# A change to a kernel

A Trainium2 kernel in raw Bass. Each change is traced through the code before it is run; then its result is given, and at the end why.

## The inputs

From the reference program:

~~~python
kernel_name = 'mk_prb_d1_jaxref_r4_0ad9c4'
_drawn_inputs = setup_inputs
def setup_inputs(seed: int=0):
    np.random.seed(seed)
    _w = jnp.asarray
    def _L0_attn_setup():
        import jax, jax.numpy as jnp
        import numpy as np
        NUM_HEADS = 16
        PHI = 1.6180339887
        STRIDE = 4
        LOCAL = 8
        def _strided_allowed(S):
            i = jnp.arange(S)[:, None]
            j = jnp.arange(S)[None, :]
            return (j % STRIDE == 0) | (jnp.abs(i - j) <= LOCAL)
        key = jax.random.key(seed)
        ks = jax.random.split(key, 6)
        B, S, H = (2, 512, 256)
        scale = H ** (-0.5)
        x = jax.random.normal(ks[0], (B, S, H), jnp.float32)
        q_w = jax.random.normal(ks[1], (H, H), jnp.float32) * scale
        k_w = jax.random.normal(ks[2], (H, H), jnp.float32) * scale
        v_w = jax.random.normal(ks[3], (H, H), jnp.float32) * scale
        o_w = jax.random.normal(ks[4], (H, H), jnp.float32) * scale
        o_b = jax.random.normal(ks[5], (H,), jnp.float32) * 0.01
        unity_scale = jnp.asarray(PHI, jnp.float32)
        return {'x': x, 'q_w': q_w, 'k_w': k_w, 'v_w': v_w, 'o_w': o_w, 'o_b': o_b, 'unity_scale': unity_scale}
    _L0_attn_in = _L0_attn_setup()
    def _L0_ffn_setup():
        import jax, jax.numpy as jnp
        import numpy as np
        FP8_MAX = 448.0
        key = jax.random.key(seed)
        k_x, k_w, k_b = jax.random.split(key, 3)
        B, S, IN, OUT = (4, 2048, 256, 256)
        x = jax.random.normal(k_x, (B, S, IN), dtype=jnp.float32)
        w_fp32 = jax.random.normal(k_w, (OUT, IN), dtype=jnp.float32)
        weight_fp8 = w_fp32.astype(jnp.float8_e4m3fn).astype(jnp.float32)
        bias = jax.random.normal(k_b, (OUT,), dtype=jnp.float32)
        input_scale = jnp.ones((1,), dtype=jnp.float32)
        weight_scale = jnp.ones((1,), dtype=jnp.float32)
        return {'x': x, 'weight_fp8': weight_fp8, 'bias': bias, 'input_scale': input_scale, 'weight_scale': weight_scale}
    _L0_ffn_in = _L0_ffn_setup()
    _d = {'L0_attn_x': _L0_attn_in['x'], 'L0_attn_q_w': _L0_attn_in['q_w'], 'L0_attn_k_w': _L0_attn_in['k_w'], 'L0_attn_v_w': _L0_attn_in['v_w'], 'L0_attn_o_w': _L0_attn_in['o_w'], 'L0_attn_o_b': _L0_attn_in['o_b'], 'L0_attn_unity_scale': _L0_attn_in['unity_scale'], 'L0_ffn_weight_fp8': _L0_ffn_in['weight_fp8'], 'L0_ffn_bias': _L0_ffn_in['bias'], 'L0_ffn_input_scale': _L0_ffn_in['input_scale'], 'L0_ffn_weight_scale': _L0_ffn_in['weight_scale']}
    _x0 = _d['L0_attn_x']
    _d['L0_attn_x'] = jax.random.normal(jax.random.fold_in(jax.random.key(seed), 1), (4, 2048, 256), dtype=_x0.dtype)
    del _x0
    return _d
def setup_inputs(seed=0):
    import zlib
    import numpy as np
    out = dict(_drawn_inputs(seed))
    spreads = {}
    factors = {'L0_attn_q_w': 8.0,
     'L0_attn_k_w': 8.0,
     'L0_attn_v_w': 8.0,
     'L0_attn_o_w': 8.0,
     'L0_attn_o_b': 200.0,
     'L0_ffn_bias': 3.561}
    for name, (base, spread) in spreads.items():
        noise = np.random.default_rng([zlib.crc32(name.encode()), seed]).standard_normal(out[name].shape)
        drawn = base * np.exp(spread * noise) if base else spread * noise
        out[name] = jnp.asarray(drawn.astype(out[name].dtype))
    for name, factor in factors.items():
        out[name] = (out[name] * factor).astype(out[name].dtype)
    return out
~~~

## The kernel

This version passes the check below. Parts that the changes do not touch are left out, as marked.

~~~python
from contextlib import ExitStack
import concourse.bass as bass
from concourse import mybir
F32 = mybir.dt.float32
BF16 = mybir.dt.bfloat16
F16 = mybir.dt.float16
I32 = mybir.dt.int32
ALU = mybir.AluOpType
ACT = mybir.ActivationFunctionType
AX_X = mybir.AxisListType.X
B, S, H = 4, 2048, 256
NH, D = 16, 16
P = 128
KC = H // P
CH = 512
TT = CH // P
CPB = S // CH
G, HG = 4, 4
NIT = B * G
STEPS = NIT * CPB
STRIDE, LOCAL = 4, 8
NS = S // STRIDE
WIN = (P + 2 * LOCAL) // STRIDE * (STRIDE - 1)
WSTEP = P // STRIDE * (STRIDE - 1)
WPAD = LOCAL // STRIDE * (STRIDE - 1)
PARTS = 3
KR = 6 * D
KM = KR + PARTS
UNIT = NS + WIN
KTAIL = 32
QSLOTS = 4
K_PARTS = (0, 1, 2, 0, 1, 0)
Q_PARTS = (0, 0, 0, 1, 1, 2)
VW = 2 * D
EPS = 1e-5
FP8_MAX = 448.0
FP8_MIN_NORMAL = 2.0 ** -6
ROUND = 1.5 * 2.0 ** 20
BIG = 1e30
MASKS = 3
def chunks(eng, body):
    for n in range(-1, 3):
        body(0, n)
    with eng.Fori(0, B - 2) as j:
        for n in range(3, 3 + CPB):
            body(j, n)
    for n in range(B * CPB - CPB - 1, B * CPB):
        body(0, n)
def load_k(eng, dram, k_op, loaded, it, rows=range(len(K_PARTS))):
# ... lines 50 to 57 left out
def part_project(nc, io, dram, keep):
    with ExitStack() as ctx:
        def sb(name, shape, dt=F32):
            return ctx.enter_context(nc.sbuf_tensor(name, shape, dt))
        def sem(name):
            return ctx.enter_context(nc.semaphore(name))
        ps = ctx.enter_context(nc.psum_tensor("ps_project", [P, 8, CH], F32))
# ... lines 65 to 96 left out
        rest_loaded = sem("rest_loaded")
        masks_ready = sem("masks_ready")
        ones_set = sem("first_ones_set")
# ... lines 100 to 130 left out
        base = keep["base"].rearrange("p (c t) f -> p c (t f)", t=TT)
        x_in = keep["base"].rearrange("p (c t) f -> p c t f", t=TT)
        spare = keep["base"].rearrange("p t f -> p (t f)")[:, (B - 1) * S // P * H:]
        key_mask_f = spare[:, 0:MASKS * CH].rearrange("p (m n) -> p m n", m=MASKS)
        max_mask_f = spare[:, MASKS * CH:MASKS * (CH + UNIT)].rearrange("p (m n) -> p m n", m=MASKS)
        zeros = spare[0:NIT, -LOCAL * HG * VW // 2:]
        block = ctx.enter_context(nc.Block())
        def half(j, n):
            return CPB // 2 * j + n // 2
        @block.sync
        def _(sp):
            sp.dma_start(x_in[:, 0], x_rows[0]).then_inc(x_loaded[0], 16)
            sp.dma_start(unity[:, 0:1], io["unity"].partition_broadcast(P)).then_inc(unity_loaded, 16)
            sp.dma_start(scales[:, 0:1], io["input_scale"].partition_broadcast(P)).then_inc(scales_loaded, 16)
            sp.dma_start(scales[:, 1:2], io["weight_scale"].partition_broadcast(P)).then_inc(scales_loaded, 16)
            sp.dma_start(bias[:], io["ffn_bias"].partition_broadcast(P)).then_inc(scales_loaded, 16)
            sp.dma_start(bias_o[:], io["o_b"].partition_broadcast(P)).then_inc(scales_loaded, 16)
            sp.dma_start(keep["ident"][:], io["ident"]).then_inc(ident_loaded, 16)
            sp.dma_start(x_in[:, 1], x_rows[1]).then_inc(x_loaded[1], 16)
            sp.dma_start(wq[:], io["q_w"].rearrange("(k p) f -> p k f", p=P)).then_inc(wq_loaded, 16)
            for w, name in ((wk, "k_w"), (wv, "v_w")):
                sp.dma_start(w[:], io[name].rearrange("(k p) f -> p k f", p=P)).then_inc(w_loaded, 16)
            sp.dma_start(w8[:], io["w8T"].rearrange("(k p) f -> p k f", p=P)).then_inc(w8_loaded, 16)
            sp.dma_start(max_mask_f, io["max_mask"].rearrange("m p n -> p m n")).then_inc(rest_loaded, 16)
            sp.dma_start(key_mask_f, io["key_mask"].rearrange("m p n -> p m n")).then_inc(rest_loaded, 16)
            sp.dma_start(keep["wo"][:], io["o_w"].rearrange("(k p) f -> p k f", p=P)).then_inc(rest_loaded, 16)
            sp.wait_ge(zeros_set, 1)
            for edge in (0, LOCAL + S):
                for half_edge in range(2):
                    rows = slice(edge + half_edge * LOCAL // 2, edge + (half_edge + 1) * LOCAL // 2)
                    sp.dma_start(dram["v"][:, rows, :].rearrange("i t w -> i (t w)"), zeros).then_inc(pads_stored, 16)
            def body(j, n):
                c = CPB * j + n
                if not (isinstance(c, int) and c + 3 > B * CPB - 1):
                    sp.wait_ge(xn_ready, c + 2)
                    if isinstance(c, int) and c == 2:
                        sp.wait_ge(masks_ready, 3)
                        sp.wait_ge(pads_stored, 16 * 4)
                    sp.dma_start(x_in[:, c + 3], x_rows[c + 3]).then_inc(x_loaded[(n + 1) % 2], 16)
                if isinstance(c, int) and c < 0:
                    return
                b4, cq, k = (j + n // CPB) * G, n % CPB, n % 2
                pair = (j + n // CPB) * KC
                ns = CH // STRIDE
                for w, part in ((0, 0), (0, 1), (1, 0), (0, 2), (1, 1), (None, None), (1, 2)):
                    if w is None:
                        sp.wait_ge(v_copied, c + 1)
                        for t in range(TT):
                            row = LOCAL + cq * CH + t * P
                            sp.dma_start(dram["v"][bass.ds(b4, G), row:row + P, :].rearrange("g p w -> p g w"),
                                         v_sb[:, k, t].rearrange("p (g h) w -> p g (h w)", g=G)).then_inc(v_stored[k], 16)
                        continue
                    sp.wait_ge((hi_ready, mid_ready, lo_ready)[part], 2 * c + w + 1)
                    spans = [(cq * ns, 0, ns), (NS + cq * (CH - ns), ns, CH)] if w else [(cq * CH, 0, CH)]
                    pairs = dram["qk"][w][part].rearrange("(m u) r s -> m (u r) s", u=2)
                    for to, a, e in spans:
                        sp.dma_start(
                            pairs[bass.ds(pair, KC), :, to:to + e - a].rearrange("m r s -> r m s"),
                            qk_parts[:, k, w, part, :, a:e]).then_inc(qk_stored[k], 16)
                if isinstance(c, int) and c == B * CPB - CPB:
                    for par in range(2):
                        sp.wait_ge(qk_stored[par], 16 * 9 * half(j, n))
                    load_k(sp, dram, keep["k_op"], keep["k_loaded"][0], 0)
                    load_q(sp, dram, keep["q_op"], keep["q_loaded"][0], 0, 0, 0)
            chunks(sp, body)
            sp.wait_ge(pads_stored, 16 * 4)
            for k in range(2):
                sp.wait_ge(qk_stored[k], 16 * 9 * B * CPB // 2)
                sp.wait_ge(v_stored[k], 16 * TT * B * CPB // 2)
        @block.gpsimd
        def _(pool):
            nc.gpsimd.memset(zeros, 0.0).then_inc(zeros_set, 1)
            nc.gpsimd.memset(v_sb[:, 0, :, :, D:VW], 1.0).then_inc(v_set, 1)
            nc.gpsimd.memset(v_sb[:, 1, :, :, D:VW], 1.0).then_inc(v_set, 1)
            def body(j, n):
                c = CPB * j + n
                k = n % 2
                if isinstance(c, int) and c < 0:
                    return
                pool.wait_ge(power_ready, c + 1)
                if not (isinstance(c, int) and c < 1):
                    pool.wait_ge(f_ready, c)
                    pool.wait_ge(lo_ready, 2 * c)
                nc.gpsimd.tensor_tensor(quant[:], quant[:], power[:], ALU.add).then_inc(sum_ready, 1)
                pool.wait_ge(sum_ready, c + 1)
                pool.wait_ge(hi_ready, 2 * c + 1)
                nc.gpsimd.tensor_tensor(y8[:, k], quant[:], power[:], ALU.subtract).then_inc(y8_ready, 1)
                if isinstance(c, int) and c == 1:
                    pool.wait_ge(y8_ready, 2)
                    nc.gpsimd.memset(keep["k_op"][KR:KM, 0:HG * S], -1.0).then_inc(ones_set, 1)
                    pool.wait_ge(ones_set, 1)
                if isinstance(c, int) and c == 0:
                    pool.wait_ge(rest_loaded, 16 * 3)
                    nc.gpsimd.tensor_copy(keep["max_mask"][:], max_mask_f).then_inc(masks_ready, 1)
                    nc.gpsimd.tensor_copy(keep["key_mask"][:], key_mask_f).then_inc(masks_ready, 1)
                    nc.gpsimd.tensor_copy(keep["ident_bf"][:], keep["ident"][:]).then_inc(masks_ready, 1)
                    pool.wait_ge(masks_ready, 3)
                    pool.wait_ge(pads_stored, 16 * 4)
            chunks(pool, body)
        @block.scalar
# ... lines 231 to 236 left out
            def body(j, n):
                c = CPB * j + n
                k = n % 2
                main = not (isinstance(c, int) and c < 0)
                ahead = not (isinstance(c, int) and c + 1 > B * CPB - 1)
                if main:
                    act.wait_ge(q_ready, c + 1)
                    if not (isinstance(c, int) and c < 2):
                        act.wait_ge(qk_stored[k], 16 * 9 * half(j, n))
                    nc.scalar.activation(qk_parts[:, k, 0, 0], ps_q, ACT.Copy).then_inc(hi_ready, 1)
                if ahead:
                    act.wait_ge(t_ready, c + 2)
                    if not (isinstance(c, int) and c < 1):
                        act.wait_ge(v_ready, c)
                        act.wait_ge(scaled_ready, c)
                    nc.scalar.activation(xnT[:, (n + 1) % 2], ps_t, ACT.Copy).then_inc(xnT_ready, 1)
                if main:
                    act.wait_ge(rest_ready, 2 * c + 1)
                    nc.scalar.activation(qk_parts[:, k, 0, 1], rest[:, 0], ACT.Copy).then_inc(mid_ready, 1)
                if ahead:
                    if not main:
                        act.wait_ge(bias_ready, 4)
                    else:
                        act.wait_ge(y8_ready, c + 1)
                    act.wait_ge(xnT_ready, c + 2)
                    nc.scalar.activation(quant[:], xnT[:, (n + 1) % 2], ACT.Copy,
                                         scale=scales[:, 2:3]).then_inc(scaled_ready, 1)
                deviation(j, n, 2)
                if main:
                    act.wait_ge(k_ready, c + 1)
                    nc.scalar.activation(qk_parts[:, k, 1, 0], ps_k, ACT.Copy).then_inc(hi_ready, 1)
                    act.wait_ge(rest_ready, 2 * c + 2)
                    nc.scalar.activation(qk_parts[:, k, 1, 1], rest[:, 1], ACT.Copy).then_inc(mid_ready, 1)
                    act.wait_ge(v_ready, c + 1)
                    if isinstance(c, int) and c == 0:
                        act.wait_ge(v_set, 2)
                    if not (isinstance(c, int) and c < 2):
                        act.wait_ge(v_stored[k], 16 * TT * half(j, n))
                    nc.scalar.activation(
                        v_sb[:, k].rearrange("p t h w -> p (t h) w")[:, :, 0:D],
                        ps_v.rearrange("p a (t w) -> p (a t) w", w=D), ACT.Copy).then_inc(v_copied, 1)
# ... lines 278 to 362 left out
            def body(j, n):
                c, k = CPB * j + n, n % 2
                main = not (isinstance(c, int) and c < 0)
                if main and not (isinstance(c, int) and c < 1):
                    add_linear(c - 1)
                row_stats(j, n + 2)
                if main:
                    cut(c, k, 0)
                variance(j, n + 2)
                fp8_power(j, n + 1)
                if isinstance(c, int) and c == -1:
                    prepare_linear()
                deviation(j, n + 2)
                if main:
                    cut(c, k, 1)
                    low_part(c, k, 0)
                normalise(j, n + 2)
                if main:
                    low_part(c, k, 1)
# ... lines 382 to 461 left out
ROUNDS = NS // P + 1
ENTRIES = ROUNDS * HG + 1
S_BANKS = 3
OUTS = 3
FIRST, LAST = -2, STEPS + 2
def entries(s):
    out = []
    for r in range(ROUNDS - 1):
        if r == 1 and -1 <= s and s + 1 < STEPS:
            out.append(("negmax",))
        if 0 <= s < STEPS:
            out += [("far", r, h) for h in range(HG // 2)]
            out += [("near", h) for h in range(HG) if max(h, 1) == r]
            out += [("far", r, h) for h in range(HG // 2, HG)]
    return out
def part_attend(nc, dram, keep, out):
    class Step:
        def __init__(self, j, n):
            self.j, self.n = j, n
        def at(self, d=0):
            return 2 * CPB * self.j + self.n + d
        def exists(self, d=0):
            return not isinstance(self.at(d), int) or 0 <= self.at(d) < STEPS
        def queries(self, d=0):
            return (self.n + d) % CPB
        def slot(self, d=0):
            return (self.n + d) % QSLOTS
        def iteration(self, d=0):
            return 2 * self.j + (self.n + d) // CPB
        def parity(self, d=0):
            return (self.n + d) // CPB % 2
        def half_iteration(self, d=0):
            return self.j + (self.n + d) // CPB // 2
        def entries(self):
            return entries(self.n)
# ... lines 497 to 500 left out
        def entry(self, kind, d=0):
            return self.begun(d) + entries(self.n + d).index(kind) + 1
        def bank(self, kind):
            return (1 + self.entries().index(kind)) % S_BANKS if self.n >= 0 else 0
# ... lines 505 to 517 left out
    with ExitStack() as ctx:
        def sb(name, shape, dt=F32):
            return ctx.enter_context(nc.sbuf_tensor(name, shape, dt))
        def sem(name):
            return ctx.enter_context(nc.semaphore(name))
        ps = ctx.enter_context(nc.psum_tensor("ps_attend", [P, 8, CH], F32))
        ps_s = [ps[:, i] for i in range(S_BANKS)]
        ps_u = [ps[:, S_BANKS + 2 * i:S_BANKS + 2 * i + 2].rearrange("p a k -> p (a k)") for i in range(2)]
        ps_o = ps[:, S_BANKS + 4]
        q_op = keep["q_op"]
        k_op = [keep["k_op"], sb("k_op1", [P, HG * S + KTAIL], BF16)]
# ... lines 529 to 534 left out
        negmax = sb("negmax", [P, 2, PARTS, HG, TT], BF16)
        negmax_rows = sb("negmax_rows", [PARTS * HG * TT, 2, P], BF16)
# ... lines 537 to 539 left out
        tails_set = sem("tails_set")
        ones_set = sem("ones_set")
# ... lines 542 to 549 left out
        u_used = sem("u_used")
        peak_chain = sem("peak_chain")
        negmax_ready = sem("negmax_ready")
        negmax_stored = sem("negmax_stored")
        negmax_loaded = sem("negmax_loaded")
        sums_stored = sem("sums_stored")
        sums_loaded = sem("sums_loaded")
# ... lines 557 to 570 left out
        def load_heads(eng, b, n, i):
            rows = dram["attn"][bass.ds(b * G + 2 * i, 2), :, n * CH:(n + 1) * CH].rearrange(
                "g (h r) s -> (g h) r s", r=VW)
            eng.dma_start(heads[:, n, i], rows[:, 0:D]).then_inc(heads_loaded[n], 16)
        block = ctx.enter_context(nc.Block())
        def window(h, tile):
            return h * S + NS - WPAD + WSTEP * tile
        @block.gpsimd
        def _(pool):
            for par in range(2):
                nc.gpsimd.memset(k_op[par][:, HG * S:], 0.0).then_inc(tails_set, 1)
            pool.wait_ge(tails_set, 2)
            nc.gpsimd.memset(k_op[1][KR:KM, 0:HG * S], -1.0).then_inc(ones_set, 1)
            pool.wait_ge(ones_set, 1)
            def add_bias(c):
                rows = base[:, c].rearrange("p (t f) -> p t f", t=TT)
                nc.gpsimd.tensor_tensor(rows, rows, keep["bias"][:].unsqueeze(1).broadcast_to([P, TT, H]),
                                        ALU.add).then_inc(bias_added, 1)
            def body(st):
                if st.exists(-3):
                    rows = out_rows[:, (st.n - 3) % OUTS]
                    pool.wait_ge(negmax_ready, min(st.at(1), STEPS))
                    pool.wait_ge(shares_loaded, 16 * st.at(-2))
                    nc.gpsimd.tensor_tensor(rows, rows, share_rows[:], ALU.mult).then_inc(attn_ready, 1)
                if st.exists(2):
                    if st.exists(-3):
                        pool.wait_ge(attn_ready, st.at(-2))
                    pool.wait_ge(u_used, st.units() + HG * TT)
                    done, parts, top = 3 * st.at(2), negmax[:, st.n % 2], peak[:, st.n % 2]
                    nc.gpsimd.tensor_copy(parts[:, 0], top).then_inc(peak_chain, 1)
                    pool.wait_ge(peak_chain, done + 1)
                    nc.gpsimd.tensor_tensor(peak_rest[:], top, parts[:, 0], ALU.subtract).then_inc(peak_chain, 1)
                    pool.wait_ge(peak_chain, done + 2)
                    nc.gpsimd.tensor_copy(parts[:, 1], peak_rest[:]).then_inc(peak_chain, 1)
                    pool.wait_ge(peak_chain, done + 3)
                    nc.gpsimd.tensor_tensor(parts[:, 2], peak_rest[:], parts[:, 1],
                                            ALU.subtract).then_inc(negmax_ready, 1)
                if st.exists() and st.n % G == 1:
                    add_bias(st.n // G)
            unrolled(body)
        @block.sync
        def _(sp):
            def load_v(it, par, windows=range(-1, STRIDE - 1)):
                v = dram["v"][it]
                for r in windows:
# ... lines 616 to 618 left out
                    else:
                        to = v_op[par][r:WIN:STRIDE - 1, NS // P:, :]
                        src = bass.AP(tensor=v.tensor, offset=v.offset + (1 + r) * HG * VW,
                                      ap=[[STRIDE * HG * VW, WIN // 3], [P * HG * VW, S // P], [1, HG * VW]])
                    sp.dma_start(to, src).then_inc(v_loaded[par], 16)
            load_v(0, 0)
            def load_piece(st, piece):
                place, it, par = st.queries(), st.iteration(CPB), st.parity(CPB)
                if not st.exists() or not st.exists(CPB - place):
                    return
# ... lines 629 to 637 left out
            def body(st):
                if st.n >= 1:
                    sp.wait_ge(s_ready, st.begun())
                if st.exists(3):
                    load_q(sp, dram, q_op, q_loaded[st.slot(3)], st.iteration(3), st.queries(3), st.slot(3))
                elif st.at(3) < STEPS + CPB:
                    if st.at(3) == STEPS:
                        for k in range(OUTS):
                            sp.wait_ge(attn_stored[k], 16 * len(range(k, G * CPB, OUTS)))
                    for i in range(KC):
                        load_heads(sp, 0, st.slot(3), i)
                load_piece(st, 0)
                if st.exists(-3):
                    sp.wait_ge(attn_ready, st.at(-2))
                    cols = slice(st.queries(-3) * CH, (st.queries(-3) + 1) * CH)
                    sp.dma_start(dram["attn"][st.iteration(-3), :, cols], out_rows[:, (st.n - 3) % OUTS]
                                 ).then_inc(attn_stored[(st.n - 3) % OUTS], 16)
                if st.exists(-2):
                    sp.wait_ge(shares_ready, st.at(-1))
                    sp.dma_start(dram["shares"].rearrange("h (p w) -> (h p) w", w=HG * CH // P), shares[:]
                                 ).then_inc(shares_stored, 16)
                if st.exists(-1):
                    sp.wait_ge(out_copied, st.at())
                    sp.dma_start(dram["sums"], out_rows[D::VW, (st.n - 1) % OUTS]).then_inc(sums_stored, 16)
                load_piece(st, 1)
                if st.exists(-2):
                    sp.wait_ge(shares_stored, 16 * st.at(-1))
                    sp.dma_start(share_rows[:], dram["shares"].unsqueeze(1).broadcast_to([HG, VW, CH])
                                 ).then_inc(shares_loaded, 16)
                if st.exists(-1):
                    sp.wait_ge(sums_stored, 16 * st.at())
                    sp.dma_start(sums[:], dram["sums"].rearrange("h (p w) -> (h p) w", w=HG * CH // P)
                                 ).then_inc(sums_loaded, 16)
# ... lines 671 to 677 left out
        def _(act):
            def copy_out(st):
                act.wait_ge(pv_done, ROUNDS * st.at())
                if st.exists(-1 - OUTS):
                    act.wait_ge(attn_stored[(st.n - 1) % OUTS], 16 * ((st.n - 1) // OUTS))
                nc.scalar.activation(out_rows[:, (st.n - 1) % OUTS], ps_o, ACT.Copy).then_inc(out_copied, 1)
            def store_negmax(st):
                par = st.n % 2
                act.wait_ge(s_used, st.entry(("negmax",)))
                act.dma_start(dram["negmax"][par].rearrange("a (k q) -> (a k) q", q=P),
                              negmax_rows[:, par]).then_inc(negmax_stored, 16)
            def load_negmax(st):
                act.wait_ge(negmax_stored, 16 * st.at(2))
                act.dma_start(q_op[KR:KM, st.slot(1)].rearrange("a h s -> a (h s)"),
                              dram["negmax"][st.n % 2]).then_inc(negmax_loaded, 16)
            def body(st):
                todo = st.entries()
                for kind in todo:
                    act.wait_ge(s_ready, st.entry(kind))
                    if kind[0] == "negmax":
                        if st.n >= 1:
                            act.wait_ge(negmax_stored, 16 * st.at())
                        ins = nc.scalar.activation(negmax_rows[:, st.n % 2],
                                                   ps_s[st.bank(kind)][0:PARTS * HG * TT, 0:P], ACT.Copy)
                    elif kind[0] == "far":
                        r, h = kind[1:]
                        if h == 0 and st.n >= 1:
                            act.wait_ge(pv_done, ROUNDS * st.at(-1) + r + 1)
                        ins = nc.scalar.activation(probs[:, r, h], ps_s[st.bank(kind)], ACT.Exp)
                    else:
                        h = kind[1]
                        if h == 0 and st.n >= 1:
                            act.wait_ge(pv_done, ROUNDS * st.at())
                        ins = nc.scalar.activation(probs[0:WIN, ROUNDS - 1, h], ps_s[st.bank(kind)][0:WIN], ACT.Exp)
                    ins.then_inc(s_used, 1)
                    if kind == ("far", 1, 1) and st.n >= 1:
                        copy_out(st)
                    if ("negmax",) in todo:
                        if kind == ("far", 1, 1) or st.n == -1:
                            store_negmax(st)
                        if kind == ("far", 2, 1) or st.n == -1:
                            load_negmax(st)
                if st.n == STEPS:
                    copy_out(st)
            unrolled(body)
# ... lines 723 to 737 left out
        def _(dve):
            def body(st):
                def turn_sums():
                    dve.wait_ge(sums_loaded, 16 * st.at(-1))
                    if st.exists(-3):
                        dve.wait_ge(shares_stored, 16 * st.at(-2))
                    nc.vector.reciprocal(shares[:], sums[:]).then_inc(shares_ready, 1)
                if st.exists(-2) and not st.exists(2):
                    turn_sums()
                for i in range(HG * TT if st.exists(2) else 0):
                    if i == HG and st.exists(-2):
                        turn_sums()
                    tile, h = i // HG, i % HG
                    mask = {0: 0, S // P - 1: 2}.get(st.queries(2) * TT + tile, 1)
                    dve.wait_ge(u_ready, st.units() + i + 1)
                    nc.vector.tensor_tensor_reduce(masked[:, i % 2], ps_u[i % 2][:, 0:UNIT], keep["max_mask"][:, mask], 1.0,
                                                   -3e38, ALU.add, ALU.max,
                                                   peak[:, st.n % 2, h, tile:tile + 1]).then_inc(u_used, 1)
            unrolled(body)
            dve.wait_ge(bias_added, B * CPB)
            with dve.Fori(0, B) as j:
                for n in range(CPB):
                    c = CPB * j + n
                    dve.wait_ge(y_ready, c + 1)
                    nc.vector.tensor_tensor(base[:, c], ps_y[n].rearrange("p a f -> p (a f)"), base[:, c],
                                            ALU.add).then_inc(total_ready, 1)
        @block.tensor
        def _(pe):
            def score(st, kind):
                q, k, bank = q_op[0:KM, st.slot()], k_op[st.parity()], ps_s[st.bank(kind)]
                if kind == ("far", 0, 0):
                    pe.wait_ge(negmax_loaded, 16 * st.at(1))
                    if st.n == 1:
                        pe.wait_ge(ones_set, 1)
                if not (st.n <= 0 and st.entry(kind) <= S_BANKS):
                    pe.wait_ge(s_used, st.entry(kind) - S_BANKS)
                if kind[0] == "negmax":
                    pe.wait_ge(negmax_ready, st.at(2))
                    parts = negmax[:, (st.n + 1) % 2].rearrange("p a h t -> p (a h t)")
                    ins = nc.tensor.matmul(bank[0:PARTS * HG * TT, 0:P], parts, keep["ident_bf"][:], start=True, stop=True)
                elif kind[0] == "far":
                    r, h = kind[1:]
                    ins = nc.tensor.matmul(bank, k[0:KM, h * S + r * P:h * S + (r + 1) * P], q[:, h],
                                           start=True, stop=True)
                else:
                    h = kind[1]
                    mask = {0: 0, CPB - 1: 2}.get(st.queries(), 1)
                    nc.tensor.matmul(bank, keep["ident_bf"][:], keep["key_mask"][:, mask], start=True, stop=False)
                    for t in range(TT):
                        at = window(h, st.queries() * TT + t)
                        ins = nc.tensor.matmul(bank[:, t * P:(t + 1) * P], k[0:KM, at:at + P],
                                               q[:, h, t * P:(t + 1) * P], start=False, stop=(t == TT - 1))
                ins.then_inc(s_ready, 1)
            def unit(st, tile, h):
                i = tile * HG + h
                q, k = q_op[0:KR, st.slot(2)], k_op[st.parity(2)]
                if i == 0:
                    pe.wait_ge(q_loaded[st.slot(2)], 16 * len(Q_PARTS) * (st.iteration(2) + 1))
                    if st.queries(2) == 0:
                        pe.wait_ge(k_loaded[st.parity(2)], 16 * len(K_PARTS) * (st.half_iteration(2) + 1))
                if i >= 2 or st.n > FIRST:
                    pe.wait_ge(u_used, st.units() + i - 1)
                at = window(h, st.queries(2) * TT + tile)
                cols = q[:, h, tile * P:(tile + 1) * P]
                nc.tensor.matmul(ps_u[i % 2][:, 0:NS], cols, k[0:KR, h * S:h * S + NS], start=True, stop=True)
                nc.tensor.matmul(ps_u[i % 2][:, NS:UNIT], cols, k[0:KR, at:at + WIN],
                                 start=True, stop=True).then_inc(u_ready, 1)
            def weigh(st, d, r):
                v = v_op[st.parity(d)]
                if r == 0:
                    if st.queries(d) == 0:
                        pe.wait_ge(v_loaded[st.parity(d)], 64 * (st.half_iteration(d) + 1))
                    if st.n + d >= 1:
                        pe.wait_ge(out_copied, st.at(d))
                if r < ROUNDS - 1:
                    pe.wait_ge(s_used, st.entry(("far", r, HG - 1), d))
                    for h in range(HG):
                        ins = nc.tensor.matmul(ps_o[h * VW:(h + 1) * VW], v[:, r, h * VW:(h + 1) * VW], probs[:, r, h],
                                               start=(r == 0), stop=False)
                else:
                    pe.wait_ge(s_used, st.entry(("near", HG - 1), d))
                    for t in range(TT):
                        tile = NS // P + st.queries(d) * TT + t
                        for h in range(HG):
                            ins = nc.tensor.matmul(ps_o[h * VW:(h + 1) * VW, t * P:(t + 1) * P],
                                                   v[0:WIN, tile, h * VW:(h + 1) * VW],
                                                   probs[0:WIN, r, h, t * P:(t + 1) * P],
                                                   start=False, stop=(t == TT - 1))
                ins.then_inc(pv_done, 1)
            def body(st):
                for r in range(ROUNDS - 1):
                    if ("negmax",) in st.entries() and r == 1:
                        score(st, ("negmax",))
                    for h in range(HG):
                        if st.exists(2):
                            unit(st, r, h)
                        if st.exists():
                            score(st, ("far", r, h))
                        if r == 0 and h % 2 == 1 and st.exists(-1):
                            weigh(st, -1, ROUNDS - 2 + h // 2)
                        if h == HG // 2 - 1 and st.exists():
                            for kind in [("near", n) for n in range(HG) if max(n, 1) == r]:
                                score(st, kind)
                    if r >= 1 and st.exists():
                        weigh(st, 0, r - 1)
            def project(j, n):
                c = CPB * j + n
                pe.wait_ge(heads_loaded[n], 16 * KC * (j + 1))
                if not isinstance(c, int):
                    pe.wait_ge(total_ready, c - CPB + 1)
                elif n == 0:
                    pe.wait_ge(s_used, ENTRIES * STEPS)
                    pe.wait_ge(u_used, HG * TT * STEPS)
                    pe.wait_ge(out_copied, STEPS)
                for t in range(TT):
                    for i in range(KC):
# ... lines 854 to 864 left out
def build(nc, io, out):
    dram = {
        "qk": [nc.dram_tensor(f"{n}_parts_dram", [PARTS, NIT, HG * D, S], BF16).ap() for n in "qk"],
        "v": nc.dram_tensor("v_dram", [NIT, LOCAL + S + LOCAL, HG * VW], F32).ap(),
        "attn": nc.dram_tensor("attn_dram", [NIT, HG * VW, S], F32).ap(),
        "sums": nc.dram_tensor("sums_dram", [HG, CH], F32).ap(),
        "shares": nc.dram_tensor("shares_dram", [HG, CH], F32).ap(),
        "negmax": nc.dram_tensor("negmax_dram", [2, PARTS, HG * CH], BF16).ap(),
    }
    with ExitStack() as ctx:
        def sb(name, shape, dt=F32):
            return ctx.enter_context(nc.sbuf_tensor(name, shape, dt))
        keep = {
            "ident": sb("ident", [P, P]),
            "ident_bf": sb("ident_bf", [P, P], BF16),
            "max_mask": sb("max_mask", [P, MASKS, UNIT], BF16),
            "key_mask": sb("key_mask", [P, MASKS, CH], BF16),
            "base": sb("base", [P, B * S // P, H]),
            "bias": sb("bias", [P, H]),
            "q_op": sb("q_op", [P, QSLOTS, HG, CH], BF16),
            "k_op": sb("k_op0", [P, HG * S + KTAIL], BF16),
            "q_loaded": [ctx.enter_context(nc.semaphore(f"q_loaded{i}")) for i in range(QSLOTS)],
            "k_loaded": [ctx.enter_context(nc.semaphore(f"k_loaded{i}")) for i in range(2)],
            "wo": sb("wo", [P, KC, H]),
        }
        part_project(nc, io, dram, keep)
        part_attend(nc, dram, keep, out)
def kernel(L0_attn_x, L0_attn_q_w, L0_attn_k_w, L0_attn_v_w, L0_attn_o_w, L0_attn_o_b, L0_attn_unity_scale,
           L0_ffn_weight_fp8, L0_ffn_bias, L0_ffn_input_scale, L0_ffn_weight_scale):
    import numpy as np
# ... lines 895 to 899 left out
    near = np.abs(rel[:, None] - q[None, :]) <= LOCAL
    seen = np.stack([np.stack([near] * TT, 1)] * MASKS)
    seen[0, :, 0] &= (rel >= 0)[:, None]
    seen[MASKS - 1, :, TT - 1] &= (rel < P)[:, None]
    key_mask = np.zeros((MASKS, P, CH), np.float32)
    key_mask[:, :WIN] = np.where(seen, np.float32(0), np.float32(-BIG)).reshape(MASKS, WIN, CH)
    max_mask = np.zeros((MASKS, P, UNIT), np.float32)
    for m, tile in enumerate((0, 1, TT - 1)):
        max_mask[m, :, NS:] = np.where(seen[m, :, tile].T, np.float32(0), np.float32(-BIG))
    def columns(w):
        w = np.asarray(w).reshape(H, KC, G // KC, HG, D)
        return np.ascontiguousarray(w.transpose(0, 1, 2, 4, 3)).reshape(H, H)
    arrays = {
# ... lines 913 to 922 left out
        "weight_scale": np.asarray(L0_ffn_weight_scale),
        "ident": np.eye(P, dtype=np.float32),
        "max_mask": np.ascontiguousarray(max_mask),
        "key_mask": np.ascontiguousarray(key_mask),
    }
    nc = bacc.Bacc("TRN2", target_bir_lowering=False, num_devices=1)
    io = {n: nc.dram_tensor(f"in_{n}", a.shape, mybir.dt.from_np(a.dtype), kind="ExternalInput").ap()
          for n, a in arrays.items()}
    out = nc.dram_tensor("out", [B, S, H], F32, kind="ExternalOutput").ap()
# ... lines 932 to 935 left out
~~~

## The check

Each version is built for the chip and then run in the instruction-level simulator with its race detector on. The run must end, and the outputs must be finite and agree with the reference within bounds. A version can fail by a data race, a semaphore race, a deadlock, NaN or inf, wrong values, a read of memory that it has not written, or a refusal by the build. The simulator fills memory that was never written with NaN and refuses most reads of bytes that still belong to an earlier tile.

## Change 1, to the kernel above

~~~diff
--- before.py
+++ after.py
@@ -33,10 +33,11 @@
 Q_PARTS = (0, 0, 0, 1, 1, 2)
 VW = 2 * D
 EPS = 1e-5
+BANDS = ((1, 18), (6, 6), (21, 5))
 FP8_MAX = 448.0
 FP8_MIN_NORMAL = 2.0 ** -6
 ROUND = 1.5 * 2.0 ** 20
-BIG = 1e30
+BIG = 2.0 ** 100
 MASKS = 3
 def chunks(eng, body):
     for n in range(-1, 3):
@@ -131,8 +132,7 @@
         base = keep["base"].rearrange("p (c t) f -> p c (t f)", t=TT)
         x_in = keep["base"].rearrange("p (c t) f -> p c t f", t=TT)
         spare = keep["base"].rearrange("p t f -> p (t f)")[:, (B - 1) * S // P * H:]
-        key_mask_f = spare[:, 0:MASKS * CH].rearrange("p (m n) -> p m n", m=MASKS)
-        max_mask_f = spare[:, MASKS * CH:MASKS * (CH + UNIT)].rearrange("p (m n) -> p m n", m=MASKS)
+        max_mask_f = spare[:, 0:MASKS * UNIT].rearrange("p (m n) -> p m n", m=MASKS)
         zeros = spare[0:NIT, -LOCAL * HG * VW // 2:]
         block = ctx.enter_context(nc.Block())
         def half(j, n):
@@ -152,7 +152,10 @@
                 sp.dma_start(w[:], io[name].rearrange("(k p) f -> p k f", p=P)).then_inc(w_loaded, 16)
             sp.dma_start(w8[:], io["w8T"].rearrange("(k p) f -> p k f", p=P)).then_inc(w8_loaded, 16)
             sp.dma_start(max_mask_f, io["max_mask"].rearrange("m p n -> p m n")).then_inc(rest_loaded, 16)
-            sp.dma_start(key_mask_f, io["key_mask"].rearrange("m p n -> p m n")).then_inc(rest_loaded, 16)
+            sp.dma_start(keep["k_op"][KM:P], io["near_k"].bitcast(BF16)).then_inc(keep["bands_loaded"], 16)
+            for slot in range(QSLOTS):
+                sp.dma_start(keep["q_op"][KM:P, slot], io["near_q"].bitcast(BF16)[:, slot * CH:(slot + 1) * CH].unsqueeze(1)
+                             .broadcast_to([P - KM, HG, CH])).then_inc(keep["bands_loaded"], 16)
             sp.dma_start(keep["wo"][:], io["o_w"].rearrange("(k p) f -> p k f", p=P)).then_inc(rest_loaded, 16)
             sp.wait_ge(zeros_set, 1)
             for edge in (0, LOCAL + S):
@@ -164,7 +167,7 @@
                 if not (isinstance(c, int) and c + 3 > B * CPB - 1):
                     sp.wait_ge(xn_ready, c + 2)
                     if isinstance(c, int) and c == 2:
-                        sp.wait_ge(masks_ready, 3)
+                        sp.wait_ge(masks_ready, 2)
                         sp.wait_ge(pads_stored, 16 * 4)
                     sp.dma_start(x_in[:, c + 3], x_rows[c + 3]).then_inc(x_loaded[(n + 1) % 2], 16)
                 if isinstance(c, int) and c < 0:
@@ -220,11 +223,10 @@
                     nc.gpsimd.memset(keep["k_op"][KR:KM, 0:HG * S], -1.0).then_inc(ones_set, 1)
                     pool.wait_ge(ones_set, 1)
                 if isinstance(c, int) and c == 0:
-                    pool.wait_ge(rest_loaded, 16 * 3)
+                    pool.wait_ge(rest_loaded, 16 * 2)
                     nc.gpsimd.tensor_copy(keep["max_mask"][:], max_mask_f).then_inc(masks_ready, 1)
-                    nc.gpsimd.tensor_copy(keep["key_mask"][:], key_mask_f).then_inc(masks_ready, 1)
                     nc.gpsimd.tensor_copy(keep["ident_bf"][:], keep["ident"][:]).then_inc(masks_ready, 1)
-                    pool.wait_ge(masks_ready, 3)
+                    pool.wait_ge(masks_ready, 2)
                     pool.wait_ge(pads_stored, 16 * 4)
             chunks(pool, body)
         @block.scalar
@@ -464,17 +466,17 @@
 S_BANKS = 3
 OUTS = 3
 FIRST, LAST = -2, STEPS + 2
+SCORES = (
+    ("far", 0, 0), ("far", 0, 1), ("far", 0, 2), ("negmax",), ("far", 0, 3),
+    ("far", 1, 0), ("far", 1, 1), ("near", 0), ("far", 1, 2), ("far", 1, 3),
+    ("near", 1), ("far", 2, 0), ("far", 2, 1), ("far", 2, 2), ("near", 2),
+    ("near", 3), ("far", 2, 3), ("far", 3, 0), ("far", 3, 1), ("far", 3, 2),
+    ("far", 3, 3),
+)
 def entries(s):
-    out = []
-    for r in range(ROUNDS - 1):
-        if r == 1 and -1 <= s and s + 1 < STEPS:
-            out.append(("negmax",))
-        if 0 <= s < STEPS:
-            out += [("far", r, h) for h in range(HG // 2)]
-            out += [("near", h) for h in range(HG) if max(h, 1) == r]
-            out += [("far", r, h) for h in range(HG // 2, HG)]
-    return out
-def part_attend(nc, dram, keep, out):
+    return [kind for kind in SCORES
+            if (-1 <= s and s + 1 < STEPS if kind == ("negmax",) else 0 <= s < STEPS)]
+def part_attend(nc, io, dram, keep, out):
     class Step:
         def __init__(self, j, n):
             self.j, self.n = j, n
@@ -550,7 +552,6 @@
         u_used = sem("u_used")
         peak_chain = sem("peak_chain")
         negmax_ready = sem("negmax_ready")
-        negmax_stored = sem("negmax_stored")
         negmax_loaded = sem("negmax_loaded")
         sums_stored = sem("sums_stored")
         sums_loaded = sem("sums_loaded")
@@ -622,6 +623,7 @@
                                       ap=[[STRIDE * HG * VW, WIN // 3], [P * HG * VW, S // P], [1, HG * VW]])
                     sp.dma_start(to, src).then_inc(v_loaded[par], 16)
             load_v(0, 0)
+            sp.dma_start(k_op[1][KM:P], io["near_k"].bitcast(BF16)).then_inc(keep["bands_loaded"], 16)
             def load_piece(st, piece):
                 place, it, par = st.queries(), st.iteration(CPB), st.parity(CPB)
                 if not st.exists() or not st.exists(CPB - place):
@@ -681,22 +683,17 @@
                 if st.exists(-1 - OUTS):
                     act.wait_ge(attn_stored[(st.n - 1) % OUTS], 16 * ((st.n - 1) // OUTS))
                 nc.scalar.activation(out_rows[:, (st.n - 1) % OUTS], ps_o, ACT.Copy).then_inc(out_copied, 1)
-            def store_negmax(st):
-                par = st.n % 2
+            def move_negmax(st):
                 act.wait_ge(s_used, st.entry(("negmax",)))
-                act.dma_start(dram["negmax"][par].rearrange("a (k q) -> (a k) q", q=P),
-                              negmax_rows[:, par]).then_inc(negmax_stored, 16)
-            def load_negmax(st):
-                act.wait_ge(negmax_stored, 16 * st.at(2))
-                act.dma_start(q_op[KR:KM, st.slot(1)].rearrange("a h s -> a (h s)"),
-                              dram["negmax"][st.n % 2]).then_inc(negmax_loaded, 16)
+                act.dma_start(q_op[KR:KM, st.slot(1)].rearrange("a h (t q) -> a (h t) q", q=P),
+                              negmax_rows[:, st.n % 2]).then_inc(negmax_loaded, 16)
             def body(st):
                 todo = st.entries()
                 for kind in todo:
                     act.wait_ge(s_ready, st.entry(kind))
                     if kind[0] == "negmax":
                         if st.n >= 1:
-                            act.wait_ge(negmax_stored, 16 * st.at())
+                            act.wait_ge(negmax_loaded, 16 * st.at())
                         ins = nc.scalar.activation(negmax_rows[:, st.n % 2],
                                                    ps_s[st.bank(kind)][0:PARTS * HG * TT, 0:P], ACT.Copy)
                     elif kind[0] == "far":
@@ -713,10 +710,8 @@
                     if kind == ("far", 1, 1) and st.n >= 1:
                         copy_out(st)
                     if ("negmax",) in todo:
-                        if kind == ("far", 1, 1) or st.n == -1:
-                            store_negmax(st)
-                        if kind == ("far", 2, 1) or st.n == -1:
-                            load_negmax(st)
+                        if kind == ("far", 0, 3) or st.n == -1:
+                            move_negmax(st)
                 if st.n == STEPS:
                     copy_out(st)
             unrolled(body)
@@ -764,9 +759,11 @@
         @block.tensor
         def _(pe):
             def score(st, kind):
-                q, k, bank = q_op[0:KM, st.slot()], k_op[st.parity()], ps_s[st.bank(kind)]
+                q, k, bank = q_op[:, st.slot()], k_op[st.parity()], ps_s[st.bank(kind)]
                 if kind == ("far", 0, 0):
                     pe.wait_ge(negmax_loaded, 16 * st.at(1))
+                    if st.n == 0:
+                        pe.wait_ge(keep["bands_loaded"], 16 * (QSLOTS + 2))
                     if st.n == 1:
                         pe.wait_ge(ones_set, 1)
                 if not (st.n <= 0 and st.entry(kind) <= S_BANKS):
@@ -777,16 +774,14 @@
                     ins = nc.tensor.matmul(bank[0:PARTS * HG * TT, 0:P], parts, keep["ident_bf"][:], start=True, stop=True)
                 elif kind[0] == "far":
                     r, h = kind[1:]
-                    ins = nc.tensor.matmul(bank, k[0:KM, h * S + r * P:h * S + (r + 1) * P], q[:, h],
+                    ins = nc.tensor.matmul(bank, k[0:KM, h * S + r * P:h * S + (r + 1) * P], q[0:KM, h],
                                            start=True, stop=True)
                 else:
                     h = kind[1]
-                    mask = {0: 0, CPB - 1: 2}.get(st.queries(), 1)
-                    nc.tensor.matmul(bank, keep["ident_bf"][:], keep["key_mask"][:, mask], start=True, stop=False)
                     for t in range(TT):
                         at = window(h, st.queries() * TT + t)
-                        ins = nc.tensor.matmul(bank[:, t * P:(t + 1) * P], k[0:KM, at:at + P],
-                                               q[:, h, t * P:(t + 1) * P], start=False, stop=(t == TT - 1))
+                        ins = nc.tensor.matmul(bank[0:WIN, t * P:(t + 1) * P], k[:, at:at + WIN],
+                                               q[:, h, t * P:(t + 1) * P], start=True, stop=True)
                 ins.then_inc(s_ready, 1)
             def unit(st, tile, h):
                 i = tile * HG + h
@@ -825,21 +820,66 @@
                                                    start=False, stop=(t == TT - 1))
                 ins.then_inc(pv_done, 1)
             def body(st):
-                for r in range(ROUNDS - 1):
-                    if ("negmax",) in st.entries() and r == 1:
+                def ahead(i):
+                    if st.exists(2):
+                        unit(st, i // HG, i % HG)
+                def far(r, h):
+                    if st.exists():
+                        score(st, ("far", r, h))
+                def near(h):
+                    if st.exists():
+                        score(st, ("near", h))
+                def maxima():
+                    if ("negmax",) in st.entries():
                         score(st, ("negmax",))
-                    for h in range(HG):
-                        if st.exists(2):
-                            unit(st, r, h)
-                        if st.exists():
-                            score(st, ("far", r, h))
-                        if r == 0 and h % 2 == 1 and st.exists(-1):
-                            weigh(st, -1, ROUNDS - 2 + h // 2)
-                        if h == HG // 2 - 1 and st.exists():
-                            for kind in [("near", n) for n in range(HG) if max(n, 1) == r]:
-                                score(st, kind)
-                    if r >= 1 and st.exists():
-                        weigh(st, 0, r - 1)
+                def weigh_last(r):
+                    if st.exists(-1):
+                        weigh(st, -1, r)
+                def weigh_own(r):
+                    if st.exists():
+                        weigh(st, 0, r)
+                far(0, 0)
+                ahead(0)
+                ahead(1)
+                far(0, 1)
+                far(0, 2)
+                weigh_last(3)
+                ahead(2)
+                maxima()
+                ahead(3)
+                far(0, 3)
+                far(1, 0)
+                far(1, 1)
+                ahead(4)
+                weigh_last(4)
+                ahead(5)
+                near(0)
+                ahead(6)
+                far(1, 2)
+                far(1, 3)
+                ahead(7)
+                near(1)
+                ahead(8)
+                far(2, 0)
+                far(2, 1)
+                ahead(9)
+                weigh_own(0)
+                ahead(10)
+                far(2, 2)
+                near(2)
+                ahead(11)
+                near(3)
+                ahead(12)
+                far(2, 3)
+                far(3, 0)
+                ahead(13)
+                weigh_own(1)
+                ahead(14)
+                far(3, 1)
+                far(3, 2)
+                far(3, 3)
+                ahead(15)
+                weigh_own(2)
             def project(j, n):
                 c = CPB * j + n
                 pe.wait_ge(heads_loaded[n], 16 * KC * (j + 1))
@@ -869,7 +909,6 @@
         "attn": nc.dram_tensor("attn_dram", [NIT, HG * VW, S], F32).ap(),
         "sums": nc.dram_tensor("sums_dram", [HG, CH], F32).ap(),
         "shares": nc.dram_tensor("shares_dram", [HG, CH], F32).ap(),
-        "negmax": nc.dram_tensor("negmax_dram", [2, PARTS, HG * CH], BF16).ap(),
     }
     with ExitStack() as ctx:
         def sb(name, shape, dt=F32):
@@ -878,17 +917,17 @@
             "ident": sb("ident", [P, P]),
             "ident_bf": sb("ident_bf", [P, P], BF16),
             "max_mask": sb("max_mask", [P, MASKS, UNIT], BF16),
-            "key_mask": sb("key_mask", [P, MASKS, CH], BF16),
             "base": sb("base", [P, B * S // P, H]),
             "bias": sb("bias", [P, H]),
             "q_op": sb("q_op", [P, QSLOTS, HG, CH], BF16),
             "k_op": sb("k_op0", [P, HG * S + KTAIL], BF16),
             "q_loaded": [ctx.enter_context(nc.semaphore(f"q_loaded{i}")) for i in range(QSLOTS)],
             "k_loaded": [ctx.enter_context(nc.semaphore(f"k_loaded{i}")) for i in range(2)],
+            "bands_loaded": ctx.enter_context(nc.semaphore("bands_loaded")),
             "wo": sb("wo", [P, KC, H]),
         }
         part_project(nc, io, dram, keep)
-        part_attend(nc, dram, keep, out)
+        part_attend(nc, io, dram, keep, out)
 def kernel(L0_attn_x, L0_attn_q_w, L0_attn_k_w, L0_attn_v_w, L0_attn_o_w, L0_attn_o_b, L0_attn_unity_scale,
            L0_ffn_weight_fp8, L0_ffn_bias, L0_ffn_input_scale, L0_ffn_weight_scale):
     import numpy as np
@@ -901,11 +940,21 @@
     seen = np.stack([np.stack([near] * TT, 1)] * MASKS)
     seen[0, :, 0] &= (rel >= 0)[:, None]
     seen[MASKS - 1, :, TT - 1] &= (rel < P)[:, None]
-    key_mask = np.zeros((MASKS, P, CH), np.float32)
-    key_mask[:, :WIN] = np.where(seen, np.float32(0), np.float32(-BIG)).reshape(MASKS, WIN, CH)
     max_mask = np.zeros((MASKS, P, UNIT), np.float32)
     for m, tile in enumerate((0, 1, TT - 1)):
         max_mask[m, :, NS:] = np.where(seen[m, :, tile].T, np.float32(0), np.float32(-BIG))
+    place = np.arange(-WPAD, S - NS + WPAD)
+    rows = np.concatenate([np.arange(n)[:, None] == place // size % n for size, n in BANDS])
+    close = np.abs(STRIDE * (place // 3) + 1 + place % 3 - np.arange(S)[:, None]) <= LOCAL
+    near_q = np.where(rows.astype(int) @ close.T.astype(int), np.float32(0), np.float32(-BIG))
+    near_k = np.zeros((P - KM, HG * S + KTAIL), np.float32)
+    for h in range(HG):
+        near_k[:, h * S + NS:(h + 1) * S] = rows[:, WPAD:-WPAD]
+        near_k[:, h * S + NS - WPAD:h * S + NS] = 1
+    for h in range(HG + 1):
+        near_k[:, h * S:h * S + WPAD] = 1
+    def bf16_bits(a):
+        return np.ascontiguousarray(a.astype(np.float32).view(np.uint32) >> 16).astype(np.uint16)
     def columns(w):
         w = np.asarray(w).reshape(H, KC, G // KC, HG, D)
         return np.ascontiguousarray(w.transpose(0, 1, 2, 4, 3)).reshape(H, H)
@@ -923,7 +972,8 @@
         "weight_scale": np.asarray(L0_ffn_weight_scale),
         "ident": np.eye(P, dtype=np.float32),
         "max_mask": np.ascontiguousarray(max_mask),
-        "key_mask": np.ascontiguousarray(key_mask),
+        "near_q": bf16_bits(near_q),
+        "near_k": bf16_bits(near_k),
     }
     nc = bacc.Bacc("TRN2", target_bir_lowering=False, num_devices=1)
     io = {n: nc.dram_tensor(f"in_{n}", a.shape, mybir.dt.from_np(a.dtype), kind="ExternalInput").ap()
~~~

### Trace

1. Hunks in order.
 - Constants: `BANDS` added; `BIG` becomes 2^100.
 - part_project views: `key_mask_f` goes; `max_mask_f` moves to the start of `spare`.
 - sp: key-mask load replaced by `near_k` into `keep["k_op"][KM:P]` and four `near_q` loads into `q_op[KM:P, slot]`, all on `bands_loaded`.
 - sp and pool counts: `masks_ready` 3→2, `rest_loaded` 48→32; one copy removed.
 - `SCORES` replaces the generated entry order; `part_attend` gains `io`.
 - `negmax_stored` removed; sp adds `near_k` into `k_op[1][KM:P]`.
 - ACT: `move_negmax` replaces the DRAM round trip.
 - PE: near scores contract over 128 rows into `bank[0:WIN]`; body reordered.
 - build/kernel: `negmax_dram` and `key_mask` removed; `near_q`, `near_k` made.

2. Sizes. KM = 96+3 = 99, so P-KM = 29 = 18+6+5. `place` has 1536+12 = 1548 entries, `near_q` is 29×2048, and `near_k` is 29×8224, the width of `k_op`. Each `near_q` slice is 29×512 broadcast over HG into 29×4×512. QSLOTS = 4 and S/CH = 4, so slot equals query chunk. Sizes agree.

3. Do the bands admit a key that is not near? A query has 12 or 13 consecutive near places. Band one admits near + 18m. Band two uses blocks of 6 modulo 6; 13 places cover at most 3 blocks, and odd m moves 3 blocks modulo 6, landing outside. For m = ±2, ±4 the shifts are 36 and 72. If the near places straddle a 21-block edge B|B+1, their offsets are 9..20 in B and 0..11 in B+1: +36 gives B+2 or B+3, +72 gives B+3 or B+4, -36 gives B-2 or B-1, -72 gives B-3 or B-2; none is B or B+1 modulo 5. Without a straddle the shift moves 1 to 4 blocks. The window is 108 wide, so shift 108 never occurs. The mask is right; 2^100 is exact in BF16 and 29 of them stay finite in fp32.

4. Mask counts. `rest_loaded` now carries max_mask and wo, 32. `masks_ready` has two increments, max_mask and ident_bf, and both waiters ask for 2. Agreed.

5. Entry order. `SCORES` has 16 far, 4 near and 1 negmax = 21 = ENTRIES. The PE body issues far00, far01, far02, negmax, far03, far10, far11, near0, far12, far13, near1, far20, far21, far22, near2, near3, far23, far30..far33: the same list. 21 is a multiple of 3, so banks rotate across steps; the last step has 20 and the step -1 has 1, making 21·64 in total. `begun` is left out.

6. Can the new order deadlock? ACT's `copy_out` follows far(1,1) and waits `pv_done` 5·n. PE's `weigh_last(4)` comes after ahead(4); it waits for the previous step's near(3) and needs no score later than far(1,1). `weigh_own(0)` waits for far(0,3) and `out_copied`, both reachable by then. Negmax at step n uses `negmax_ready` n+2, made from units issued in PE body n-1; the pool's waits in that body concern older steps. No cycle found in the printed lines.

7. negmax move. ACT waits `s_used` for the negmax entry, then sends 48×128 into three rows of 16×128. Element order (a, h, t, q) matches on both sides, with `parts` giving rows (a h t). Destination partitions stand in dim 0, as the Trainium skill's DMA page requires. Unequal grouping with equal counts also appears in the untouched `share_rows` load. Buffer reuse at step n waits `negmax_loaded` 16·n, which covers load n-2. PE at far(0,0) waits 16·(n+1). Closed.

8. near PSUM. Each `t` writes columns t·128..t·128+127 with `start=True`. The Trainium skill's PSUM page says first_mm clears bits, not data, so earlier slices survive; no slice accumulates afterwards. ACT reads only `[0:WIN]`, all written. Window end: h=3, tile 15 gives at = 6144+506+1440 = 8090, plus 108 = 8198 ≤ 8224.

9. Who writes rows 99..127 of the two k operands? In part_attend the pool starts with `nc.gpsimd.memset(k_op[par][:, HG * S:], 0.0).then_inc(tails_set, 1)`. This spans all 128 partitions, columns 8192..8223. The new DMA `sp.dma_start(k_op[1][KM:P], io["near_k"].bitcast(BF16))` spans rows 99..127 and columns 0..8223. They overlap on 29 partitions × 32 columns, 64 bytes each.

10. Is anything between them? On sp the printed sequence is `load_v(0, 0)` and then the DMA. No printed line there waits on `tails_set`; three lines inside `load_v`'s loop are left out. On the pool, the memsets are the first instructions and wait on nothing. `bands_loaded` is waited on only by PE before far(0,0) at n=0, so it orders the DMA before PE, not against the pool. Both are writes, with different data: zeros against ones in columns 8192..8197. No printed wait closes this.

11. Same question for `k_op[0]`. Its `near_k` load is issued in part_project and counted on `bands_loaded`, but sp's closing waits there name only `pads_stored`, `qk_stored` and `v_stored`. The pool then zeroes its tail in part_attend with no wait on that DMA. The Trainium skill's DMA page states that order within a queue does not give completion order. What the block's exit adds is not visible; the `k_op[1]` pair sits in one block and does not depend on that.

12. Would values show it? The six columns are the right-hand pads. If zeroed, their score is 0 and the probability 1, but the matching v rows are the zero pads, ones columns included, so the product is 0. The result is probably numerically the same whichever write wins; the conflict itself remains. The rows 96..98 memset of ones is disjoint from rows 99 up.

13. Forecast: arithmetic, counts and order hold. The first fault is the unordered double write of the tail of `k_op[1]` by the pool memset and the sp DMA at the start of part_attend, present on every schedule, with the `k_op[0]` tail as a second possible instance. A data race is expected.

Verdict before the run: it fails with a data race (chance of passing: 7 in 100).

### Result

The version failed with a data race.

~~~text
RaceCondition: Single-core race (core 0)
WRITE(k_op1) without proper synchronization with prior op WRITE(k_op1) which is Pool instruction #45, but this WRITE is only synchronized with Pool instructions through #43. The current op is SDMA packets on HWDGE queue of SP (qSPDynamicHW) engines 0 (#261 on engine 0).
Prior Instruction I-2600 :  PL Memset out=[dt.bfloat16@k_op1_set+8192:[[8224, 128], [1, 32]]] mode=Const constant=0  update:S[tails_set]++1
Current Instruction I-3389 :  SP DMACopy out=[dt.bfloat16@k_op1_set+814176:[[8224, 29], [1, 8224]]] in=[dt.bfloat16@in_near_k_set:[[8224, 29], [1, 8224]]] queue=qSPDynamicHW mode=Copy oob_is_err=True cce_op=AluOpType.bypass single_packet=False ant_dge_precooked=True  update:S[bands_loaded]+=16
~~~

## Trying a fix

Steps 9 and 10 found it: I-2600, Pool #45, writes 128 rows by 32 columns at 8192 of `k_op1`; I-3389 starts at 814176 = 99 * 8224. Limiting the memset to rows below `KM` separates both writers and also removes step 11's `k_op[0]` overlap, which a wait on `tails_set` would not.

~~~diff
--- before.py
+++ after.py
@@ -580,5 +580,5 @@
         def _(pool):
             for par in range(2):
-                nc.gpsimd.memset(k_op[par][:, HG * S:], 0.0).then_inc(tails_set, 1)
+                nc.gpsimd.memset(k_op[par][0:KM, HG * S:], 0.0).then_inc(tails_set, 1)
             pool.wait_ge(tails_set, 2)
             nc.gpsimd.memset(k_op[1][KR:KM, 0:HG * S], -1.0).then_inc(ones_set, 1)
~~~

The memset keeps rows 0..98 and each `near_k` load fills rows 99..127 through column 8223, so no byte has two writers and none stays unwritten. The band tail now keeps its ones, which mask the right-hand pads. Counts and space do not change. The remaining risk is a later fault that the early stop hid, in the new score order or in left-out lines; the printed waits show none, so a pass is likely. Chance of passing: 84 in 100.

The patched version passed the check.

The run confirms that the reported pair is gone and that the check finds no later fault behind it; the patched version was not run on a chip. The patch cures the fault by leaving rows 99 up to the `near_k` loads alone. It adds no wait and gives up no part of the change. The same line covers `k_op[0]`, whose overlap no run reported or tested alone.

## Why change 1 failed

Two writes of the same bytes from different engines need an ordering between them; the rule comes from the message. Before the change, the memset was the only printed writer of the tail in rows 99 up, so it needed no wait against a load.

On a chip the engines are independent, so either write may land last (not run). If the zeros win, columns 8192 to 8197 lose the ones of `near_k`; the matching v rows are the zeroed pads, so the output is probably unchanged. The race is real, its harm doubtful.

The trace in hindsight. The forecast was right. Steps 9 and 10 decided it, and they hold. The result settles step 10's doubt about the lines left out of `load_v`: nothing there orders the pair.

Step 12 calls the memset of rows 96 to 98 one of ones; it writes -1.0, which changes nothing about the overlap.

Step 11's second instance, `k_op[0]`, was not reported, and whether the end of the first block orders it is not printed. The patched version lacks that overlap too, since its zeros stop at row 98. Steps 5 and 6 rested on the left-out `begun` and `unrolled`; the passing run bears out that the new order does not deadlock in the simulator.

To carry over. When rows of an operand gain a new writer, list every other read and write of that tensor, whole-height memsets of its tail included, and look for a wait or a barrier that orders each overlapping pair.
